# A change to a kernel

A Trainium2 kernel in raw Bass. Each change is traced through the code before it is run; then its result is given, and at the end why.

## The inputs

From the reference program:

~~~python
kernel_name = 'mk_adj_preln_d2_adj_r2_819f32'
~~~

The reference program's inputs, by name, type and shape:

~~~text
x: float32 [3327, 256]
adj: float32 [3327, 3327]
L0_gnn_W1: float32 [256, 64]
L0_gnn_W2: float32 [64, 64]
L0_gnn_W3: float32 [256, 64]
L0_gnn_U1: float32 [2, 256, 256]
L0_gnn_U2: float32 [2, 256, 256]
L0_gnn_U3: float32 [2, 256, 256]
L0_gnn_gamma: float32 [256]
L0_gnn_beta: float32 [256]
L1_gnn_weight: float32 [256, 256]
L1_gnn_bias: float32 [256]
L1_gnn_node_w: float32 [256, 1]
L1_gnn_edge_w: float32 [256, 256]
~~~

## The kernel

This version passes the check below. Parts that the changes do not touch are left out, as marked.

~~~python
from contextlib import ExitStack
import numpy as np
import concourse.bass as bass
from concourse import mybir
ALU = mybir.AluOpType
ACT = mybir.ActivationFunctionType
F32 = mybir.dt.float32
F16 = mybir.dt.float16
BF16 = mybir.dt.bfloat16
AX = mybir.AxisListType
P = 128
N = 3327
NT = -(-N // P)
NPAD = NT * P
D = 256
DA = 64
KC = D // P
# ... lines 18 to 23 stand in the diff
EPS = 1e-5
P_NUC = 0.9
NEG_BIG = -9000000000000000.0
BISECT = 19
LOG_STEP = 8.0
LEAST = 0.9 * (1 - P_NUC) / N
HROW = D + 1 + NT
TRIPLES = -(-NT // 3)
BEATS = 2 * BISECT + 2
MARGIN = 2.0 ** -19
PIECES = (0, 7, 14, 20, 26)
NPIECE = len(PIECES) - 1
class Own:
    def __init__(self, eng, sem):
        self.eng, self.sem, self.base, self.n = eng, sem, 0, 0
    def start(self, base):
        self.base, self.n = base, 0
    def link(self, ins):
        self.n += 1
        ins.then_inc(self.sem, 1)
        self.eng.wait_ge(self.sem, self.base + self.n)
def chunk_width(c):
    return min(CH, N - c * CH)
def group_blocks(q):
    return range(GRP * q, min(GRP * q + GRP, NT))
def program(nc, x, adjT, adjR, W1T, W2, W3, U1, U2, U3, gamma, beta, weight, bias, node_w, edge_w, ident_in, out):
    with ExitStack() as ctx:
        def scratch(name, shape):
            return nc.dram_tensor(name, shape, F32, kind="Internal").ap()
        h_d = scratch("h_d", (NT, P, D))
        sx_d = [scratch(f"sx{s}_d", (NT, P, D * (s + 1))) for s in range(2)]
# ... lines 55 to 61 stand in the diff
            return ctx.enter_context(nc.semaphore(name))
        sb = sb_in(ctx)
        ident = sb("ident", [P, P], F32)
        rinv = sb("rinv", [P, NT], F32)
        cinv = sb("cinv", [P, NT], F32)
        rsum = sb("rsum", [P, NT], F32)
        csum = sb("csum", [P, NT], F32)
        def spread(stat):
            return stat.unsqueeze(2).to_broadcast([P, NT, D])
        def normalize(own, act_in, act_out, v, sq, mean, var, root, inv, tmp):
            own.link(nc.vector.tensor_reduce(mean[:], v[:], AX.X, ALU.add))
            own.link(nc.vector.tensor_scalar(mean[:], mean[:], 1.0 / D, None, ALU.mult))
            nc.vector.tensor_tensor(v[:], v[:], spread(mean[:]), ALU.subtract).then_inc(act_in, 1)
            own.eng.wait_ge(act_in, 1)
            own.eng.wait_ge(act_out, 1)
            own.link(nc.vector.tensor_reduce(var[:], sq[:], AX.X, ALU.add))
            nc.vector.tensor_scalar(var[:], var[:], 1.0 / D, EPS, ALU.mult, ALU.add).then_inc(act_in, 1)
            own.eng.wait_ge(act_in, 2)
            own.eng.wait_ge(act_out, 2)
            own.link(nc.vector.reciprocal(inv[:], root[:]))
            own.link(nc.vector.tensor_tensor(tmp[:], inv[:], inv[:], ALU.mult))
            own.link(nc.vector.tensor_tensor(tmp[:], tmp[:], var[:], ALU.mult))
            own.link(nc.vector.tensor_scalar(tmp[:], tmp[:], -0.5, 1.5, ALU.mult, ALU.add))
            own.link(nc.vector.tensor_tensor(inv[:], inv[:], tmp[:], ALU.mult))
            own.link(nc.vector.tensor_tensor(v[:], v[:], spread(inv[:]), ALU.mult))
        def square_and_root(act, act_in, act_out, v, sq, var, root):
            act.wait_ge(act_in, 1)
            nc.scalar.activation(sq[:], v[:], ACT.Square).then_inc(act_out, 1)
            act.wait_ge(act_in, 2)
            nc.scalar.activation(root[:], var[:], ACT.Sqrt).then_inc(act_out, 1)
        with ExitStack() as l0:
            sb0 = sb_in(l0)
            qs = sb0("qs", [P, NPAD], F16)
            kh2 = sb0("kh2", [P, NPAD], F16)
            kl2 = sb0("kl2", [P, NPAD], F16)
            wq2 = sb0("wq2", [P, KC, P], F32)
            wk2 = sb0("wk2", [P, KC, P], F32)
            with ExitStack() as s0:
# ... lines 100 to 113 stand in the diff
            hth = sb1("hth", [P, KC, NPAD], F16)
            htl = sb1("htl", [P, KC, NPAD], F16)
            sup = sb1("sup", [P, NT, 2 * D], F16)
            natt = sb1("natt", [P, NT], F32)
            phase_mid(nc, sem, psum, sb_in, locals())
            phase_edges(nc, sem, psum, sb_in, locals())
def phase_h(nc, sem, psum, sb_in, env):
    x, W1T, W2, W3, ident_in = env["x"], env["W1T"], env["W2"], env["W3"], env["ident_in"]
    ident, hb, h_d = env["ident"], env["hb"], env["h_d"]
    qs, kh2, kl2, wq2, wk2 = (env[n] for n in ("qs", "kh2", "kl2", "wq2", "wk2"))
    with ExitStack() as c:
        sb = sb_in(c)
        xs = sb("xs", [P, NT, D], F32)
        xT = sb("xT", [P, 2, KC, P], F32)
        q16 = sb("q16", [P, 2, P], F16)
        w1t = sb("w1t", [DA, D], F32)
        w2 = sb("w2", [DA, DA], F32)
        sq = sb("sq", [P, NT, D], F32)
        mean, var, root, inv, tmp = (sb(n, [P, NT], F32) for n in ("mean0", "var0", "root0", "inv0", "tmp0"))
        loaded, consts, own_dve = sem("h_loaded"), sem("h_consts"), sem("h_own_dve")
        var_ready, root_ready = sem("h_var_ready"), sem("h_root_ready")
# ... lines 135 to 138 left out
        block = c.enter_context(nc.Block())
        @block.sync
        def _(sp):
            sp.dma_start(xs[:], x).then_inc(loaded, 16)
            sp.dma_start(ident[:], ident_in).then_inc(loaded, 16)
# ... lines 144 to 148 left out
            with sp.Fori(0, NPAIR) as m:
                for u in range(2):
                    sp.wait_ge(h_ready, 2 * m + u + 1)
                    sp.dma_start(h_d[bass.ds(2 * m + u, 1)].rearrange("a p d -> p (a d)"), flat(hb[:, bass.ds(2 * m + u, 1), 0:D])).then_inc(h_stored, 16)
            sp.wait_ge(h_stored, 16 * NT)
        @block.vector
        def _(dve):
            own = Own(dve, own_dve)
            dve.wait_ge(loaded, 96)
            nc.vector.memset(hb[:, :, D:D + 1], 1.0).then_inc(consts, 1)
            nc.vector.memset(hb[:, :, D + 1:HROW], 0.0).then_inc(consts, 1)
# ... lines 160 to 162 left out
            with dve.Fori(0, NPAIR) as m:
                for u in range(2):
                    t = 2 * m + u
                    own.start(base + PER * t)
                    nc.vector.tensor_scalar(flat(hb[:, bass.ds(t, 1), 0:D]), flat(xs[:, bass.ds(t, 1), :]), 0.0, None,
                                            ALU.max).then_inc(h_ready, 1)
                    cols = bass.ds(t * P, P)
                    dve.wait_ge(k_high, t + 1)
                    nc.vector.tensor_tensor(kl2[:, cols], psum[2][:, 0:P], kh2[:, cols], ALU.subtract)
                    dve.wait_ge(q_high, t + 1)
                    own.link(nc.vector.tensor_tensor(qs[DA:P, cols], psum[3][DA:P, 0:P], q16[DA:P, 0, :], ALU.subtract))
                    nc.vector.tensor_copy(qs[0:DA, cols], q16[0:DA, 0, :]).then_inc(qk_taken, 1)
        @block.scalar
        def _(act):
            act.wait_ge(w12_done, 1)
            for half in range(2):
                nc.scalar.activation(wq2[:, :, half * DA:(half + 1) * DA],
                                     psum[0][:, 0:KC * DA].rearrange("p (c n) -> p c n", c=KC), ACT.Copy).then_inc(w12_ready, 1)
            env["square_and_root"](act, var_ready, root_ready, xs, sq, var, root)
            act.sem_inc(qk_taken, 1)
            with act.Fori(0, NPAIR) as m:
                for u in range(2):
                    t = 2 * m + u
                    act.wait_ge(xt_done, t + 1)
                    nc.scalar.activation(xT[:, u], psum[1][:, 0:D].rearrange("p (c n) -> p c n", c=KC), ACT.Copy).then_inc(xt_ready, 1)
                    act.wait_ge(qk_done, t + 1)
                    nc.scalar.activation(kh2[:, bass.ds(t * P, P)], psum[2][:, 0:P], ACT.Copy).then_inc(k_high, 1)
                    act.wait_ge(qk_taken, 1 + t)
                    nc.scalar.activation(q16[:, 0, :], psum[3][:, 0:P], ACT.Copy).then_inc(q_high, 1)
        @block.tensor
        def _(pe):
# ... lines 194 to 199 left out
            for m in range(NPAIR):
                for u in range(2):
# ... lines 202 to 204 left out
                    for k in range(KC):
                        last = nc.tensor.transpose(psum[1][:, k * P:(k + 1) * P], hb[:, t, k * P:(k + 1) * P], ident[:])
                    last.then_inc(xt_done, 1)
                    pe.wait_ge(xt_ready, 1 + t + 1)
                    pe.wait_ge(qk_taken, 1 + t)
                    for w, bank in ((wk2, 2), (wq2, 3)):
                        for k in range(KC):
                            last = nc.tensor.matmul(psum[bank][:, 0:P], w[:, k, :], xT[:, u, k, :], start=(k == 0), stop=(k == KC - 1))
                    last.then_inc(qk_done, 1)
def due(b, start, stop, count):
    def before(x):
        return min(max(x - start, 0), stop - start) * count // (stop - start)
    return range(before(b), before(b + 1))
def roles(g):
    return [r for r in (0, 1, 2) if 3 * g + r < NT]
def load_order(g):
    return [r for r in (2, 0, 1) if r in roles(g)]
def home(g, r):
    return 3 * (g % 2) + (r + g // 2) % 3
def rate(it):
    if it + 1 < BISECT:
# ... lines 226 to 238 stand in the diff
        sb = sb_in(c)
        rows = sb(tag + "rows", [P, 6, NPAD], F32)
        dump = sb(tag + "dump", [P, N], BF16)
        adump = sb(tag + "adump", [P, N], BF16)
        slab = sb(tag + "slab", [P, NSLAB, 7, P], F32)
# ... lines 244 to 250 stand in the diff
        mean_rate = sb(tag + "mean_rate", [P, BISECT], F32)
        if s == 0:
            strip = sb("strip", [P, 2, 7 * P], F32)
            strip_in = [sem(f"strip_in{i}") for i in range(2)]
            parts = sb("parts", [P, NT, 1 + NT], F32)
        S = {n: sem(tag + n) for n in (
            "lg_done", "lg_free", "nb_ready", "exp_done", "w_ready", "rk_ready", "tr_done", "ev_done", "ax_done",
            "acc_free", "slab_used", "sa_free", "sx_stored", "col_done", "rows_zero", "rates", "a_eval", "a_begun", "a_base", "a_over", "a_sgn", "a_fac", "a_mid", "csum_done")}
        xa_stored = [sem(f"{tag}xa_stored{i}") for i in range(2)]
        slab_in = [sem(f"{tag}slab_in{i}") for i in range(NSLAB)]
        mass_done = [sem(f"{tag}mass{r}") for r in range(2)]
        begun, mid_ready, hit_ready = ([sem(f"{tag}{n}{r}") for r in range(2)] for n in ("begun", "mid", "hit"))
        def st(t, g, r):
            k = 3 * (g % 2) + r
            return t[:, k:k + 1]
        def row(g, r):
            return rows[:, home(g, r), 0:N]
        block = c.enter_context(nc.Block())
        @block.sync
        def _(sp):
            for i in range(NPIECE * NT):
                t, p = divmod(i, NPIECE)
# ... lines 273 to 275 left out
                sp.dma_start(slab[:, i % NSLAB, 0:n, :], adjT[t, :, PIECES[p]:PIECES[p + 1], :]).then_inc(slab_in[i % NSLAB], 16)
                if s == 0:
                    if i >= 2:
                        sp.wait_ge(S["slab_used"], i - 1)
                    sp.dma_start(strip[:, i % 2, 0:n * P], adjR[t, :, PIECES[p] * P:PIECES[p + 1] * P]).then_inc(strip_in[i % 2], 16)
# ... lines 281 to 286 left out
        def _(act):
# ... lines 288 to 292 left out
            def begin(g):
                act.wait_ge(S["exp_done"], LOADS.index((g, 2)) + 1)
                nc.scalar.activation(st(target, g, 2), st(Z, g, 2), ACT.Copy, scale=2.0 * P_NUC).then_inc(S["a_begun"], 1)
                nc.scalar.activation(st(mid, g, 2), st(Z, g, 2), ACT.Copy, scale=-LEAST * 2.0 ** LOG_STEP).then_inc(S["a_begun"], 1)
                act.wait_ge(S["a_begun"], 2 * (g + 1))
            def sides(g, n):
                nc.scalar.activation(base[:], st(mid, g, 2), ACT.Identity, scale=float(N), bias=st(target, g, 2)).then_inc(S["a_base"], 1)
            def settle(g, it):
                n = BISECT * g + it
                up, down = rate(it)
                last = -1.0 if it + 1 == BISECT else 1.0
                act.wait_ge(S["a_base"], n + 1)
                act.wait_ge(S["a_eval"], 2 * n + 1)
                nc.scalar.activation(over[:], cnt[:], ACT.Identity, scale=st(mid, g, 2), bias=base[:]).then_inc(S["a_over"], 1)
                act.wait_ge(S["a_over"], n + 1)
                act.wait_ge(S["a_eval"], 2 * n + 2)
                nc.scalar.activation(sgn[:], gap[:], ACT.Sign, scale=-2.0, bias=over[:]).then_inc(S["a_sgn"], 1)
                act.wait_ge(S["a_sgn"], n + 1)
                nc.scalar.activation(fac[:], sgn[:], ACT.Identity, scale=last * (down - up) / 2, bias=mean_rate[:, it:it + 1]).then_inc(S["a_fac"], 1)
                act.wait_ge(S["a_fac"], n + 1)
                nc.scalar.activation(st(mid, g, 2), st(mid, g, 2), ACT.Copy, scale=fac[:]).then_inc(S["a_mid"], 1)
                act.wait_ge(S["a_mid"], n + 1)
            def evacuate(n):
                w = P * len(group_blocks(n % NGRP))
                act.wait_ge(S["tr_done"], n + 1)
                if n >= 2:
                    act.wait_ge(S["ax_done"], n - 1)
                nc.scalar.activation(wT[:, n % 2, 0:w], psT[n % 2][:, 0:w], ACT.Copy).then_inc(S["ev_done"], 1)
            def attended(f):
                act.wait_ge(S["ax_done"], NGRP * (f + 1))
# ... lines 323 to 329 stand in the diff
            def swept(t):
                act.wait_ge(S["slab_used"], NPIECE * (t + 1))
# ... lines 332 to 339 stand in the diff
                if g >= 1:
                    quads = NGRP * len(roles(g - 1))
                    for n in due(b, 1, 1 + quads, quads):
                        evacuate(3 * NGRP * (g - 1) + n)
                    for n in due(b, 3, 3 + quads, quads):
                        if n % NGRP == NGRP - 1:
# ... lines 346 to 353 stand in the diff
                    if b in when:
                        exponent(3 * (g + 1) + when.index(b))
            act.wait_ge(S["rows_zero"], 1)
            for l in range(3):
                exponent(l)
            act.wait_ge(S["rates"], BISECT)
            for g in range(TRIPLES):
                if 2 in roles(g):
                    begin(g)
                for it in range(BISECT):
                    n = BISECT * g + it
                    if 2 in roles(g):
                        nc.scalar.activation(adump[:], row(g, 2), ACT.Sign, bias=st(mid, g, 2), accum_out=cnt[:]).then_inc(S["a_eval"], 1)
                        sides(g, n)
                    fill(g, 2 * it)
                    if 2 in roles(g):
                        act.wait_ge(S["a_eval"], 2 * n + 1)
                        nc.scalar.activation(adump[:], row(g, 2), ACT.Relu, bias=st(mid, g, 2), accum_out=gap[:]).then_inc(S["a_eval"], 1)
                    fill(g, 2 * it + 1)
                    if 2 in roles(g):
                        settle(g, it)
            for b in range(BEATS):
                fill(TRIPLES, b)
            act.wait_ge(S["sx_stored"], 16 * NT)
            for i in range(2):
                act.wait_ge(xa_stored[i], 16 * (NT // 2))
# ... lines 380 to 397 stand in the diff
                nc.vector.tensor_scalar(st(target, g, r), st(Z, g, r), P_NUC, None, ALU.mult).then_inc(begun[r], 1)
                nc.vector.tensor_scalar(st(mid, g, r), st(Z, g, r), LEAST * 2.0 ** LOG_STEP, None, ALU.mult).then_inc(begun[r], 1)
            def evaluate(g, it, r):
                n = BISECT * g + it
                if it == 0:
                    dve.wait_ge(begun[r], 2 * (g + 1))
                else:
                    dve.wait_ge(mid_ready[r], n)
                if n + r >= 1:
                    dve.wait_ge(mass_done[1 - r], n + r)
                nc.vector.scalar_tensor_tensor(out=dump[:], in0=row(g, r), scalar=st(mid, g, r), in1=row(g, r),
                                               op0=ALU.is_gt, op1=ALU.mult, accum_out=st(mass, g, r)).then_inc(mass_done[r], 1)
            def judge(g, it, r):
                n = BISECT * g + it
                up, down = rate(it)
                dve.wait_ge(mass_done[r], n + 1)
                nc.vector.tensor_scalar(st(hit, g, r), st(mass, g, r), st(target, g, r), up - down, ALU.is_ge, ALU.mult).then_inc(hit_ready[r], 1)
            def move(g, it, r):
                n = BISECT * g + it
                dve.wait_ge(hit_ready[r], n + 1)
                nc.vector.tensor_scalar(st(mid, g, r), st(hit, g, r), rate(it)[1], st(mid, g, r), ALU.add, ALU.mult).then_inc(mid_ready[r], 1)
            def cut(g, r):
                f = 3 * g + r
                if r == 2:
                    dve.wait_ge(S["a_mid"], BISECT * (g + 1))
                else:
                    dve.wait_ge(mid_ready[r], BISECT * (g + 1))
                nc.vector.scalar_tensor_tensor(out=row(g, r), in0=row(g, r), scalar=st(mid, g, r), in1=row(g, r),
                                               op0=ALU.is_gt, op1=ALU.mult,
                                               accum_out=kept[:, f % 6:f % 6 + 1]).then_inc(S["w_ready"], 1)
            def scale(f):
                dve.wait_ge(S["w_ready"], f + 1)
                if f >= 6:
# ... lines 431 to 440 stand in the diff
                for it in range(BISECT):
                    for r in range(2):
                        b = 2 * it + r
                        evaluate(g, it, r)
                        if it + r >= 1:
                            move(g, it + r - 1, 1 - r)
                        judge(g, it, r)
                        if g >= 1 and b == 2:
                            cut(g - 1, 2)
                        if g >= 1 and b == 3:
                            for q in roles(g - 1):
                                scale(3 * (g - 1) + q)
# ... lines 453 to 463 stand in the diff
            for q in roles(TRIPLES - 1):
                scale(3 * (TRIPLES - 1) + q)
            if s == 0:
                dve.wait_ge(S["col_done"], NT)
                nc.vector.tensor_reduce(csum[:], parts[:, :, 1:1 + NT].rearrange("p t j -> p j t"), AX.X, ALU.add).then_inc(S["csum_done"], 1)
                nc.vector.tensor_copy(rsum[:], parts[:, :, 0]).then_inc(S["csum_done"], 1)
                dve.wait_ge(S["csum_done"], 2)
# ... lines 471 to 493 stand in the diff
                    ins = nc.tensor.matmul(acc, slab[:, i % NSLAB, j - PIECES[p], :], s_op[:, j, 0:SN], start=False, stop=(j == NT - 1))
                if s == 0:
# ... lines 496 to 502 stand in the diff
                f, q = divmod(n, NGRP)
                g, r = DONE[f]
                if q == 0:
                    pe.wait_ge(S["w_ready"], f + 1)
                if n >= 2:
                    pe.wait_ge(S["ev_done"], n - 1)
                for k, j in enumerate(group_blocks(q)):
                    ins = nc.tensor.transpose(psT[n % 2][:, k * P:(k + 1) * P], rows[:, home(g, r), j * P:(j + 1) * P], ident[:])
# ... lines 511 to 525 stand in the diff
                    if g >= 1:
                        first = 3 * NGRP * (g - 1)
                        quads = NGRP * len(roles(g - 1))
                        for n in due(b, 0, quads, quads):
                            transposes(first + n)
                        for n in due(b, 1, 1 + quads, quads):
# ... lines 532 to 539 stand in the diff
def phase_between(nc, sem, psum, sb_in, env):
    U1, U2, U3 = env["U1"], env["U2"], env["U3"]
    ident, x2, xab, h_d, z_d = (env[n] for n in ("ident", "x2", "xab", "h_d", "z_d"))
    sx_d, xa_d, rinv, cinv, rsum, csum = (env[n] for n in ("sx_d", "xa_d", "rinv", "cinv", "rsum", "csum"))
    qs, kh2, kl2, wq2, wk2 = (env[n] for n in ("qs", "kh2", "kl2", "wq2", "wk2"))
    with ExitStack() as c:
        sb = sb_in(c)
        u12 = sb("b_u12", [P, KC, 2 * D], F32)
        u3 = sb("b_u3", [P, KC, D], F32)
        tin = sb("b_tin", [P, 2, 3, D], F32)
        xT = sb("b_xT", [P, 2, 2 * KC, P], F32)
        q16 = sb("b_q16", [P, P], F16)
        z = sb("b_z", [P, 2, D], F32)
        loaded, own_dve, own_sp = sem("b_loaded"), sem("b_own_dve"), sem("b_scales")
        t_in = [sem("b_tin0"), sem("b_tin1")]
        xt_done, xt_ready = sem("b_xt_done"), sem("b_xt_ready")
        qk_done, q_high, k_high, uz_done, z_ready, z_stored = (sem("b_" + n) for n in (
            "qk_done", "q_high", "k_high", "uz_done", "z_ready", "z_stored"))
        block = c.enter_context(nc.Block())
        @block.sync
        def _(sp):
# ... lines 561 to 563 left out
            with sp.Fori(0, NPAIR) as m:
                for u in range(2):
                    t = 2 * m + u
                    sp.wait_ge(z_ready, 1 + 2 * m)
                    for n, dram in enumerate((sx_d[0], xa_d[0], h_d)):
                        sp.dma_start(tin[:, u, n, :], dram[bass.ds(t, 1)].rearrange("a p d -> p (a d)")).then_inc(t_in[u], 16)
        @block.vector
        def _(dve):
            own = Own(dve, own_dve)
            own.link(nc.vector.tensor_scalar(csum[:], csum[:], 1.0, None, ALU.add))
            own.link(nc.vector.tensor_scalar(csum[:], csum[:], 1e-12, None, ALU.max))
            own.link(nc.vector.reciprocal(cinv[:], csum[:]))
            own.link(nc.vector.tensor_scalar(rsum[:], rsum[:], 1e-12, None, ALU.max))
            own.link(nc.vector.reciprocal(rinv[:], rsum[:]))
            PER = 5
            with dve.Fori(0, NPAIR) as m:
                for u in range(2):
# ... lines 581 to 583 left out
                    cols = bass.ds(t * P, P)
                    dve.wait_ge(t_in[u], 48 * (m + 1))
                    own.link(nc.vector.tensor_scalar(flat(x2[:, t1, 0:D]), tin[:, u, 0], rinv[:, t1], None, ALU.mult))
                    own.link(nc.vector.tensor_scalar(flat(x2[:, t1, D:2 * D]), tin[:, u, 0], cinv[:, t1], None, ALU.mult))
                    own.link(nc.vector.tensor_copy(flat(xab[:, t1, :]), tin[:, u, 1]))
                    dve.wait_ge(k_high, t + 1)
                    nc.vector.tensor_tensor(kl2[:, cols], psum[2][:, 0:P], kh2[:, cols], ALU.subtract)
                    dve.wait_ge(q_high, t + 1)
                    nc.vector.tensor_tensor(qs[DA:P, cols], psum[3][DA:P, 0:P], q16[DA:P, :], ALU.subtract)
                    nc.vector.tensor_copy(qs[0:DA, cols], q16[0:DA, :])
# ... lines 594 to 596 left out
                    own.link(nc.vector.scalar_tensor_tensor(out=z[:, u], in0=psum[4][:, 0:D], scalar=rinv[:, t1], in1=z[:, u],
                                                            op0=ALU.mult, op1=ALU.add))
                    nc.vector.scalar_tensor_tensor(out=z[:, u], in0=psum[4][:, D:2 * D], scalar=cinv[:, t1], in1=z[:, u],
                                                   op0=ALU.mult, op1=ALU.add).then_inc(z_ready, 1)
                    dve.wait_ge(z_ready, 1 + t + 1)
        @block.scalar
        def _(act):
            with act.Fori(0, NPAIR) as m:
                for u in range(2):
                    t = 2 * m + u
                    act.wait_ge(xt_done, t + 1)
                    nc.scalar.activation(xT[:, u], psum[1][:].rearrange("p (c n) -> p c n", n=P), ACT.Copy).then_inc(xt_ready, 1)
                    act.wait_ge(qk_done, t + 1)
                    nc.scalar.activation(kh2[:, bass.ds(t * P, P)], psum[2][:, 0:P], ACT.Copy).then_inc(k_high, 1)
                    act.wait_ge(z_ready, 1 + t)
                    nc.scalar.activation(q16[:], psum[3][:, 0:P], ACT.Copy).then_inc(q_high, 1)
# ... lines 613 to 616 left out
        def _(pe):
# ... lines 618 to 621 left out
            with pe.Fori(0, NPAIR) as m:
                for u in range(2):
# ... lines 624 to 626 left out
                    for n in range(2):
                        for k in range(KC):
                            b = n * KC + k
                            last = nc.tensor.transpose(psum[1][:, b * P:(b + 1) * P], tin[:, u, n, k * P:(k + 1) * P], ident[:])
# ... lines 631 to 633 left out
                    for w, bank in ((wk2, 2), (wq2, 3)):
                        for k in range(KC):
                            last = nc.tensor.matmul(psum[bank][:, 0:P], w[:, k, :], xT[:, u, KC + k, :], start=(k == 0), stop=(k == KC - 1))
# ... lines 637 to 644 left out
def phase_mid(nc, sem, psum, sb_in, env):
    U1, U2, U3 = env["U1"], env["U2"], env["U3"]
    ident, z_d, x1_d = env["ident"], env["z_d"], env["x1_d"]
    sx_d, xa_d, rinv, cinv = (env[n] for n in ("sx_d", "xa_d", "rinv", "cinv"))
    hth, htl, sup, natt = (env[n] for n in ("hth", "htl", "sup", "natt"))
    with ExitStack() as c:
        sb = sb_in(c)
# ... lines 652 to 677 left out
        block = c.enter_context(nc.Block())
        @block.sync
        def _(sp):
# ... lines 681 to 691 left out
            with sp.Fori(0, NPAIR) as m:
                for u in range(2):
                    t = 2 * m + u
                    sp.wait_ge(y_ready, 1 + 2 * m)
                    sp.dma_start(tin[:, u, 0:2, :].rearrange("p a d -> p (a d)"), flat(sx_d[1][bass.ds(t, 1)].rearrange("a p d -> p a d"))).then_inc(t_in[u], 16)
                    for n, dram in ((2, xa_d[1]), (3, z_d)):
# ... lines 698 to 702 left out
        def _(dve):
            own = Own(dve, own_dve)
            dve.wait_ge(loaded, 144)
            with dve.Fori(0, NPAIR) as m:
                for u in range(2):
# ... lines 708 to 714 left out
                    own.link(nc.vector.scalar_tensor_tensor(out=yt, in0=psum[4][:, 0:D], scalar=rinv[:, t1], in1=yt,
                                                            op0=ALU.mult, op1=ALU.add))
                    nc.vector.scalar_tensor_tensor(out=yt, in0=psum[4][:, D:2 * D], scalar=cinv[:, t1], in1=yt,
                                                   op0=ALU.mult, op1=ALU.add).then_inc(y_ready, 1)
# ... lines 719 to 722 left out
            own.link(nc.vector.tensor_tensor(y[:], y[:], gam[:].unsqueeze(1).to_broadcast(wide), ALU.mult))
# ... lines 724 to 730 left out
            with dve.Fori(0, NT) as t:
                t1 = bass.ds(t, 1)
                cols = bass.ds(t * P, P)
# ... lines 734 to 736 left out
                nc.vector.tensor_tensor(htl[:, :, cols], psum[2][:, 0:D].rearrange("p (c n) -> p c n", c=KC), hth[:, :, cols], ALU.subtract)
# ... lines 738 to 743 left out
            nc.vector.tensor_scalar(col[:, 1:2], col[:, 1:2], -1.0, None, ALU.mult).then_inc(na[3], 1)
            dve.wait_ge(na[5], 1)
            own.link(nc.vector.reciprocal(col[:, 2:3], col[:, 3:4]))
            own.link(nc.vector.tensor_scalar(natt[:], natt[:], col[:, 2:3], None, ALU.mult))
        @block.gpsimd
        def _(pool):
            pool.wait_ge(pr_taken, 1 + NT)
            nc.gpsimd.affine_select(out=natt[:], in_=natt_in[:], pattern=[[-P, NT]], base=N - 1, channel_multiplier=-1,
# ... lines 752 to 757 left out
        def _(act):
            with act.Fori(0, NT) as t:
                act.wait_ge(xt_done, t + 1)
                act.wait_ge(y_ready, 1 + t)
                nc.scalar.activation(xT[:, 0:4], psum[0][:].rearrange("p (c n) -> p c n", n=P), ACT.Copy)
                nc.scalar.activation(xT[:, 4:6], psum[1][:, 0:D].rearrange("p (c n) -> p c n", n=P), ACT.Copy).then_inc(xt_ready, 1)
            for n in range(2):
                env["square_and_root"](act, var_ready[n], root_ready[n], y, sq, var, root)
            with act.Fori(0, NT) as t:
                cols = bass.ds(t * P, P)
                act.wait_ge(ht_done, 1 + t + 1)
                nc.scalar.activation(hT[:], psum[1][:, 0:D].rearrange("p (c n) -> p c n", n=P), ACT.Copy).then_inc(ht_ready, 1)
                act.wait_ge(pr_done, t + 1)
                nc.scalar.activation(hth[:, :, cols], psum[2][:, 0:D].rearrange("p (c n) -> p c n", c=KC), ACT.Copy).then_inc(hi_ready, 1)
                nc.scalar.activation(flat(sup[:, bass.ds(t, 1), 0:D]), psum[3][:, 0:D], ACT.Copy).then_inc(hi_ready, 1)
# ... lines 773 to 775 left out
        def _(pe):
# ... lines 777 to 779 left out
            with pe.Fori(0, NPAIR) as m:
                for u in range(2):
# ... lines 782 to 784 left out
                    for n in range(3):
                        for k in range(KC):
                            b = n * KC + k
                            last = nc.tensor.transpose(psum[b // 4][:, (b % 4) * P:(b % 4 + 1) * P], tin[:, u, n, k * P:(k + 1) * P], ident[:])
# ... lines 789 to 798 left out
            with pe.Fori(0, NT) as t:
                pe.wait_ge(h2_ready, t + 1)
                pe.wait_ge(ht_ready, 1 + t)
                for k in range(KC):
                    last = nc.tensor.transpose(psum[1][:, k * P:(k + 1) * P], h2[:, k * P:(k + 1) * P], ident[:])
# ... lines 804 to 814 left out
def phase_edges(nc, sem, psum, sb_in, env):
    ident, adjR, x1_d, out = env["ident"], env["adjR"], env["x1_d"], env["out"]
    hth, htl, sup, natt = (env[n] for n in ("hth", "htl", "sup", "natt"))
    psL, psT, psA = psum[0:2], psum[2:4], psum[4:6]
    with ExitStack() as c:
        sb = sb_in(c)
# ... lines 821 to 824 left out
        wh = sb("e_wh", [P, 2, CH], F16)
        wl = sb("e_wl", [P, 2, CH], F16)
# ... lines 827 to 829 left out
        mx = sb("e_mx", [P, 2, NCH], F32)
        nb, den, fac = (sb("e_" + n, [P, 2], F32) for n in ("nb", "den", "fac"))
        S = {n: sem("e_" + n) for n in (
            "bias_in", "adj_in0", "adj_in1", "xr_in0", "xr_in1", "lg_done", "lg_free", "nb_ready", "exp_done", "w_ready",
# ... lines 834 to 840 left out
        block = c.enter_context(nc.Block())
        @block.sync
        def _(sp):
            def load(t, u):
                sp.dma_start(adj[:, u], flat(adjR[bass.ds(t, 1)].rearrange("a p d -> p a d"))).then_inc(S[f"adj_in{u}"], 16)
# ... lines 846 to 867 left out
        def _(pool):
            with pool.Fori(0, NT // 2) as m:
                for u in range(2):
# ... lines 871 to 873 left out
                    nc.gpsimd.tensor_tensor(em[:, u], em[:, u], adj[:, u], ALU.mult).then_inc(S["w_ready"], 1)
        @block.scalar
        def _(act):
            def exps(t, par):
                act.wait_ge(S["nb_ready"], t + 1)
                act.wait_ge(S["out_ready"], t + 1)
                nc.scalar.activation(em[:, par, 0:N], em[:, par, 0:N], ACT.Exp, bias=nb[:, par:par + 1],
                                     accum_out=den[:, par:par + 1]).then_inc(S["exp_done"], 1)
            def body(t, m, par, last):
                if not last:
                    exps(t + 1, 1 - par)
                for q in range(NGRP):
# ... lines 886 to 890 left out
                    nc.scalar.activation(wh[:, b, 0:w], psT[b][:, 0:w], ACT.Copy).then_inc(S["hi_done"], 1)
# ... lines 892 to 895 left out
        def _(dve):
            own = Own(dve, S["own_dve"])
            nc.vector.memset(em[:, :, N:NPAD], 0.0).then_inc(S["zero"], 1)
            PER = 3
            def penalty(t, par, m):
                dve.wait_ge(S[f"adj_in{par}"], 16 * (m + 1))
                if not isinstance(t, int):
                    dve.wait_ge(S["lg_done"], NCH * (t - 1))
                nc.vector.tensor_scalar(pen[:, par, 0:N], adj[:, par, 0:N], 0.0, NEG_BIG, ALU.is_le, ALU.mult).then_inc(S["pen_ready"], 1)
            def take(t, par):
                for ch in range(NCH):
                    b = (NCH * par + ch) % 2
                    w = chunk_width(ch)
                    dve.wait_ge(S["lg_done"], NCH * t + ch + 1)
                    nc.vector.tensor_scalar(em[:, par, ch * CH:ch * CH + w], psL[b][:, 0:w], 1.0, None, ALU.mult, ALU.max,
                                            accum_out=mx[:, par, ch:ch + 1]).then_inc(S["lg_free"], 1)
                dve.wait_ge(S["lg_free"], 2 + NCH * (t + 1))
                nc.vector.tensor_reduce(nb[:, par:par + 1], mx[:, par], AX.X, ALU.max, negate=True).then_inc(S["nb_ready"], 1)
            def body(t, m, par, last):
                own.start(1 + PER * t)
                if not last:
                    take(t + 1, 1 - par)
                for q in range(NGRP):
# ... lines 919 to 921 left out
                    nc.vector.tensor_tensor(wl[:, b, 0:w], psT[b][:, 0:w], wh[:, b, 0:w], ALU.subtract).then_inc(S["lo_done"], 1)
# ... lines 923 to 925 left out
                own.link(nc.vector.tensor_tensor(fac[:, par:par + 1], fac[:, par:par + 1], natt[:, bass.ds(t, 1)], ALU.mult))
# ... lines 927 to 930 left out
                nc.vector.scalar_tensor_tensor(out=o[:, par], in0=psA[par][:, 0:D], scalar=fac[:, par:par + 1], in1=xr[:, par],
                                               op0=ALU.mult, op1=ALU.add).then_inc(S["out_ready"], 1)
# ... lines 933 to 936 left out
            own.link(nc.vector.tensor_copy(identb[:], ident[:]))
            for u in range(2):
                penalty(u, u, 0)
            take(0, 0)
            tiles(dve, body)
        @block.tensor
        def _(pe):
            def scores(t, par):
                rows = bass.ds(t * P, P)
                pe.wait_ge(S["pen_ready"], t + 1)
                for ch in range(NCH):
                    b = (NCH * par + ch) % 2
                    w = chunk_width(ch)
                    cols = slice(ch * CH, ch * CH + w)
                    pe.wait_ge(S["lg_free"], NCH * t + ch + 1)
                    n = 0
                    for lhs, rhs in ((hth, hth), (hth, htl), (htl, hth)):
                        for k in range(KC):
                            ins = nc.tensor.matmul(psL[b][:, 0:w], lhs[:, k, rows], rhs[:, k, cols], start=(n == 0), stop=False)
                            n += 1
                    ins = nc.tensor.matmul(psL[b][:, 0:w], identb[:], pen[:, par, cols], start=False, stop=True)
                    ins.then_inc(S["lg_done"], 1)
            def body(t, m, par, last):
# ... lines 960 to 962 left out
                for q in range(NGRP + 1):
                    if q < NGRP:
                        b = (NGRP * par + q) % 2
                        pe.wait_ge(S["lo_done"], NGRP * t + q + 1)
                        for n, j in enumerate(group_blocks(q)):
                            ins = nc.tensor.transpose(psT[b][:, n * P:(n + 1) * P], em[:, par, j * P:(j + 1) * P], ident[:])
                        ins.then_inc(S["tr_done"], 1)
                    if q >= 1:
# ... lines 971 to 974 left out
                        acc = psA[par][:, 0:D]
                        for n, j in enumerate(group_blocks(q - 1)):
                            blk = slice(n * P, (n + 1) * P)
                            nc.tensor.matmul(acc, wh[:, b, blk], sup[:, j, 0:D], start=(j == 0), stop=False)
                            nc.tensor.matmul(acc, wh[:, b, blk], sup[:, j, D:2 * D], start=False, stop=False)
                            ins = nc.tensor.matmul(acc, wl[:, b, blk], sup[:, j, 0:D], start=False, stop=(j == NT - 1))
                        ins.then_inc(S["ax_done"], 1)
            pe.wait_ge(S["zero"], 1)
            for n in ("lg_free", "ax_done", "lo_done", "out_ready"):
# ... lines 984 to 987 left out
def kernel(**inputs):
# ... lines 989 to 992 left out
    x[:N] = a["x"]
    adj = np.zeros((NPAD, NPAD), a["adj"].dtype)
    adj[:N, :N] = a["adj"]
    def wide(v):
        return np.ascontiguousarray(np.broadcast_to(v[None, :], (P, v.shape[0])))
    arrays = {
        "x": np.ascontiguousarray(x.reshape(NT, P, D).transpose(1, 0, 2)),
        "adjT": np.ascontiguousarray(adj.reshape(NT, P, NT, P).transpose(0, 3, 2, 1)),
        "adjR": adj.reshape(NT, P, NPAD),
# ... lines 1002 to 1015 left out
    return np.ascontiguousarray(got.transpose(1, 0, 2)).reshape(NPAD, D)[:N]
~~~

## The check

Each version is built for the chip and then run in the instruction-level simulator with its race detector on. The run must end, and the outputs must be finite and agree with the reference within bounds. A version can fail by a data race, a semaphore race, a deadlock, NaN or inf, wrong values, a read of memory that it has not written, or a refusal by the build. The simulator fills memory that was never written with NaN and refuses most reads of bytes that still belong to an earlier tile.

## Change 1, to the kernel above

~~~diff
--- before.py
+++ after.py
@@ -18,6 +18,8 @@
 HALF = NT // 2
 CH = 512
 NCH = -(-N // CH)
+WIDE = 2 * CH
+NWIDE = -(-N // WIDE)
 NPAIR = NT // 2
 GRP = 4
 NGRP = -(-NT // GRP)
@@ -55,7 +57,8 @@
         xa_d = [scratch(f"xa{s}_d", (NT, P, D)) for s in range(2)]
         z_d = scratch("z_d", (NT, P, D))
         x1_d = scratch("x1_d", (P, NT, D))
-        psum = [ctx.enter_context(nc.psum_tensor(f"bank{b}", [P, CH], F32)) for b in range(8)]
+        wide_psum = ctx.enter_context(nc.psum_tensor("banks0to3", [P, 4, CH], F32))
+        psum = [wide_psum[:, b, :] for b in range(4)] + [ctx.enter_context(nc.psum_tensor(f"bank{b}", [P, CH], F32)) for b in range(4, 8)]
         def sb_in(stack):
             return lambda name, shape, dt: stack.enter_context(nc.sbuf_tensor(name, shape, dt))
         def sem(name):
@@ -100,14 +103,14 @@
                 sbs = sb_in(s0)
                 hb = sbs("hb", [P, NT, HROW], F32)
                 phase_h(nc, sem, psum, sb_in, locals())
-                layer_step(nc, sem, psum, sb_in, 0, qs, kh2, kl2, adjT, ident, hb, hb,
+                layer_step(nc, sem, psum, wide_psum, sb_in, 0, qs, kh2, kl2, adjT, ident, hb, hb,
                            sx_d[0], xa_d[0], rsum, csum, adjR)
             with ExitStack() as s1:
                 sbs = sb_in(s1)
                 x2 = sbs("x2", [P, NT, 2 * D], F32)
                 xab = sbs("xab", [P, NT, D], F32)
                 phase_between(nc, sem, psum, sb_in, locals())
-                layer_step(nc, sem, psum, sb_in, 1, qs, kh2, kl2, adjT, ident, x2, xab,
+                layer_step(nc, sem, psum, wide_psum, sb_in, 1, qs, kh2, kl2, adjT, ident, x2, xab,
                            sx_d[1], xa_d[1], rsum, csum)
         with ExitStack() as l1:
             sb1 = sb_in(l1)
@@ -226,13 +229,16 @@
         up = 2.0 ** (LOG_STEP / 2 ** (it + 1))
         return up, 1.0 / up
     return 1.0 - MARGIN, 2.0 ** (-LOG_STEP / 2 ** it) * (1.0 - MARGIN)
-def layer_step(nc, sem, psum, sb_in, s, qs, kh2, kl2, adjT, ident, s_op, a_op, sx_d, xa_d, rsum, csum, adjR=None):
+def wide_chunk(c):
+    return min(WIDE, N - c * WIDE)
+def layer_step(nc, sem, psum, wide_psum, sb_in, s, qs, kh2, kl2, adjT, ident, s_op, a_op, sx_d, xa_d, rsum, csum, adjR=None):
     SW = D * (s + 1)
     SN = SW + (1 - s)
     SX = NT if s == 0 else 0
     tag = f"s{s}_"
     NSLAB = 2 if s else 4
-    psL, psT, psA, psS = psum[0:2], psum[2:4], psum[4:6], psum[6:8]
+    psL = [wide_psum[:, 2 * i:2 * i + 2, :].rearrange("p b n -> p (b n)") for i in range(2)]
+    psT, psA, psS = psum[4:6], psum[6], psum[7]
     LOADS = [(g, r) for g in range(TRIPLES) for r in load_order(g)]
     DONE = [(g, r) for g in range(TRIPLES) for r in roles(g)]
     with ExitStack() as c:
@@ -244,7 +250,7 @@
         wT = sb(tag + "wT", [P, 2, CH], F32)
         sx_out = sb(tag + "sx_out", [P, SW], F32)
         xa_out = sb(tag + "xa_out", [P, 2, D], F32)
-        mx = sb(tag + "mx", [P, 6, NCH], F32)
+        mx = sb(tag + "mx", [P, 6, NWIDE], F32)
         nb, Z, target, mid, hit, mass, kept, rk = (
             sb(tag + n, [P, 6], F32) for n in ("nb", "Z", "target", "mid", "hit", "mass", "kept", "rk"))
         cnt, gap, base, over, sgn, fac = (sb(tag + n, [P, 1], F32) for n in ("cnt", "gap", "base", "over", "sgn", "fac"))
@@ -323,7 +329,7 @@
                 act.wait_ge(S["rk_ready"], f + 1)
                 if f >= 2:
                     act.wait_ge(xa_stored[f % 2], 16 * (f // 2))
-                nc.scalar.activation(xa_out[:, f % 2], psA[f % 2][:, 0:D], ACT.Copy, scale=rk[:, f % 6:f % 6 + 1]).then_inc(S["acc_free"], 1)
+                nc.scalar.activation(xa_out[:, f % 2], psA[:, 0:D], ACT.Copy, scale=rk[:, f % 6:f % 6 + 1]).then_inc(S["acc_free"], 1)
                 act.wait_ge(S["acc_free"], f + 1)
                 g, r = DONE[f]
                 act.dma_start(xa_d[3 * g + r], xa_out[:, f % 2]).then_inc(xa_stored[f % 2], 16)
@@ -332,8 +338,8 @@
                 if t >= 1:
                     act.wait_ge(S["sx_stored"], 16 * t)
                 if s == 0:
-                    nc.scalar.activation(parts[:, t, :], psS[t % 2][:, D:SN + NT], ACT.Copy).then_inc(S["col_done"], 1)
-                nc.scalar.activation(sx_out[:], psS[t % 2][:, 0:SW], ACT.Copy).then_inc(S["sa_free"], 1)
+                    nc.scalar.activation(parts[:, t, :], psS[:, D:SN + NT], ACT.Copy).then_inc(S["col_done"], 1)
+                nc.scalar.activation(sx_out[:], psS[:, 0:SW], ACT.Copy).then_inc(S["sa_free"], 1)
                 act.wait_ge(S["sa_free"], t + 1)
                 act.dma_start(sx_d[t], sx_out[:]).then_inc(S["sx_stored"], 16)
             def fill(g, b):
@@ -346,8 +352,9 @@
                             attended(3 * (g - 1) + n // NGRP)
                     if b == 2:
                         swept(3 * (g - 1) + len(roles(g - 1)) - 1)
-                for k in due(b, 12, 32, 2):
-                    if g < TRIPLES and k < len(roles(g)) - 1:
+                if g < TRIPLES and b in (17, 30):
+                    k = (17, 30).index(b)
+                    if k < len(roles(g)) - 1:
                         swept(3 * g + k)
                 if g + 1 < TRIPLES:
                     when = (20, 29, 37)[-len(roles(g + 1)):]
@@ -380,18 +387,18 @@
         @block.vector
         def _(dve):
             def take(n):
-                l, ch = divmod(n, NCH)
+                l, ch = divmod(n, NWIDE)
                 g, r = LOADS[l]
-                w = chunk_width(ch)
+                w = wide_chunk(ch)
                 if ch == 0 and g >= 2:
                     old = next(q for q in roles(g - 2) if home(g - 2, q) == home(g, r))
                     dve.wait_ge(S["tr_done"], NGRP * (3 * (g - 2) + old + 1))
                 dve.wait_ge(S["lg_done"], n + 1)
-                nc.vector.tensor_scalar(rows[:, home(g, r), ch * CH:ch * CH + w], psL[n % 2][:, 0:w], 1.0, None, ALU.mult, ALU.max,
+                nc.vector.tensor_scalar(rows[:, home(g, r), ch * WIDE:ch * WIDE + w], psL[n % 2][:, 0:w], 1.0, None, ALU.mult, ALU.max,
                                         accum_out=mx[:, home(g, r), ch:ch + 1]).then_inc(S["lg_free"], 1)
             def highest(l):
                 g, r = LOADS[l]
-                dve.wait_ge(S["lg_free"], NCH * (l + 1))
+                dve.wait_ge(S["lg_free"], NWIDE * (l + 1))
                 nc.vector.tensor_reduce(st(nb, g, r), mx[:, home(g, r)], AX.X, ALU.max, negate=True).then_inc(S["nb_ready"], 1)
             def begin(g, r):
                 dve.wait_ge(S["exp_done"], LOADS.index((g, r)) + 1)
@@ -431,10 +438,10 @@
                     dve.wait_ge(S["acc_free"], f - 5)
                 nc.vector.reciprocal(rk[:, f % 6:f % 6 + 1], kept[:, f % 6:f % 6 + 1]).then_inc(S["rk_ready"], 1)
             nc.vector.memset(rows[:, :, N:NPAD], 0.0).then_inc(S["rows_zero"], 1)
-            for n in range(3 * NCH):
+            for n in range(3 * NWIDE):
                 take(n)
-                if n % NCH == NCH - 1:
-                    highest(n // NCH)
+                if n % NWIDE == NWIDE - 1:
+                    highest(n // NWIDE)
             for g in range(TRIPLES):
                 for r in range(2):
                     begin(g, r)
@@ -453,11 +460,11 @@
                         if g + 1 < TRIPLES:
                             loads = len(roles(g + 1))
                             start = 35 - 9 * loads
-                            for n in due(b - 1, start, 35, NCH * loads):
-                                if n % NCH == NCH - 1:
-                                    highest(3 * (g + 1) + n // NCH)
-                            for n in due(b, start, 35, NCH * loads):
-                                take(3 * NCH * (g + 1) + n)
+                            for n in due(b - 1, start, 35, NWIDE * loads):
+                                if n % NWIDE == NWIDE - 1:
+                                    highest(3 * (g + 1) + n // NWIDE)
+                            for n in due(b, start, 35, NWIDE * loads):
+                                take(3 * NWIDE * (g + 1) + n)
                 cut(g, 0)
                 move(g, BISECT - 1, 1)
                 cut(g, 1)
@@ -471,23 +478,27 @@
         @block.tensor
         def _(pe):
             def logits(n):
-                l, ch = divmod(n, NCH)
+                l, ch = divmod(n, NWIDE)
                 g, r = LOADS[l]
                 t = 3 * g + r
-                w = chunk_width(ch)
+                w = wide_chunk(ch)
                 if n >= 2:
                     pe.wait_ge(S["lg_free"], n - 1)
-                cols = slice(ch * CH, ch * CH + w)
+                cols = slice(ch * WIDE, ch * WIDE + w)
                 lhs = qs[:, t * P:(t + 1) * P]
-                nc.tensor.matmul(psL[n % 2][:, 0:w], lhs, kh2[:, cols], start=True, stop=False)
-                nc.tensor.matmul(psL[n % 2][:, 0:w], lhs, kl2[:, cols], start=False, stop=True).then_inc(S["lg_done"], 1)
+                for o in range(0, w, CH):
+                    v = min(CH, w - o)
+                    part = slice(cols.start + o, cols.start + o + v)
+                    nc.tensor.matmul(psL[n % 2][:, o:o + v], lhs, kh2[:, part], start=True, stop=False)
+                    ins = nc.tensor.matmul(psL[n % 2][:, o:o + v], lhs, kl2[:, part], start=False, stop=True)
+                ins.then_inc(S["lg_done"], 1)
             def sweep(i):
                 t, p = divmod(i, NPIECE)
-                acc = psS[t % 2][:, 0:SN]
-                whole = psS[t % 2][:, 0:SN + SX]
+                acc = psS[:, 0:SN]
+                whole = psS[:, 0:SN + SX]
                 if p == 0:
-                    if t >= 2:
-                        pe.wait_ge(S["sa_free"], t - 1)
+                    if t >= 1:
+                        pe.wait_ge(S["sa_free"], t)
                     nc.tensor.matmul(whole, ident[:], s_op[:, t, 0:SN + SX], start=True, stop=False)
                 pe.wait_ge(slab_in[i % NSLAB], 16 * (i // NSLAB + 1))
                 for j in range(PIECES[p], PIECES[p + 1]):
@@ -496,7 +507,7 @@
                     pe.wait_ge(strip_in[i % 2], 16 * (i // 2 + 1))
                     for j in range(PIECES[p], PIECES[p + 1]):
                         k = j - PIECES[p]
-                        ins = nc.tensor.matmul(psS[t % 2][:, SN + j:SN + j + 1], strip[:, i % 2, k * P:(k + 1) * P], s_op[:, 0, D:SN],
+                        ins = nc.tensor.matmul(psS[:, SN + j:SN + j + 1], strip[:, i % 2, k * P:(k + 1) * P], s_op[:, 0, D:SN],
                                                start=False, stop=(j == NT - 1), skip_group_check=True)
                 ins.then_inc(S["slab_used"], 1)
             def transposes(n):
@@ -511,15 +522,15 @@
                 ins.then_inc(S["tr_done"], 1)
             def attend(n):
                 f, q = divmod(n, NGRP)
-                if q == 0 and f >= 2:
-                    pe.wait_ge(S["acc_free"], f - 1)
+                if q == 0 and f >= 1:
+                    pe.wait_ge(S["acc_free"], f)
                 pe.wait_ge(S["ev_done"], n + 1)
                 for k, j in enumerate(group_blocks(q)):
-                    ins = nc.tensor.matmul(psA[f % 2][:, 0:D], wT[:, n % 2, k * P:(k + 1) * P], a_op[:, j, 0:D],
+                    ins = nc.tensor.matmul(psA[:, 0:D], wT[:, n % 2, k * P:(k + 1) * P], a_op[:, j, 0:D],
                                            start=(j == 0), stop=(j == NT - 1))
                 ins.then_inc(S["ax_done"], 1)
             pe.wait_ge(S["rows_zero"], 1)
-            for n in range(3 * NCH):
+            for n in range(3 * NWIDE):
                 logits(n)
             for g in range(TRIPLES + 1):
                 for b in range(BEATS):
@@ -532,8 +543,8 @@
                             attend(first + n)
                     if g + 1 < TRIPLES:
                         loads = len(roles(g + 1))
-                        for n in due(b, 34 - 9 * loads, 34, NCH * loads):
-                            logits(3 * NCH * (g + 1) + n)
+                        for n in due(b, 34 - 9 * loads, 34, NWIDE * loads):
+                            logits(3 * NWIDE * (g + 1) + n)
                     if g < TRIPLES:
                         for i in due(b, 3, BEATS - 1, NPIECE * len(roles(g))):
                             sweep(3 * NPIECE * g + i)
~~~

### Trace

1. Hunks in order.
 - Constants: WIDE = 1024, NWIDE = ceil(3327/1024) = 4.
 - PSUM: one tensor [P, 4, 512] for banks 0-3, with `psum[0..3]` as views of it, and banks 4-7 allocated singly.
 - Calls and signature: `wide_psum` is passed to `layer_step`.
 - `psL`: two 1024-wide views. `psT` = banks 4, 5; `psA` = bank 6; `psS` = bank 7.
 - `mx`: [P, 6, 4].
 - ACT: `attended` and `swept` read the single banks. `fill` calls `swept` at beats 17 and 30, no longer by `due(b, 12, 32, 2)`.
 - DVE: `take`, `highest` and their counts use NWIDE.
 - PE: `logits` has an inner loop over banks, `sweep` waits `sa_free >= t`, `attend` waits `acc_free >= f`.

2. Wide views. `wide_psum[:, 2i:2i+2, :]` flattened is 1024 contiguous fp32, 4 KiB per partition. In `logits` the parts start at o = 0 and 512, each within one bank, so `start=True` clears a bank that holds only that part. For ch = 3, w = 3327 - 3072 = 255, giving one part. The last `ins` carries `lg_done`, and the Trainium skill (TensorE: Matmul & The Clock Gate) states that matmuls complete in program order, so both parts have landed. A VectorE read across two banks is allowed by the Trainium skill's advanced engine details.

3. Ring of `psL`. `logits(n)` waits `lg_free >= n - 1`, so take(n-2) has completed before its banks are rewritten. `take(n)` waits `lg_done >= n + 1`. `take` and `logits` use different bank pairs otherwise. `mx` columns 0..3 are all written before `highest(l)` waits `lg_free >= 4(l+1)`. Closed.

4. Do `highest` and `exponent` still line up? With 3 loads, `take` runs by due(b, 8, 35, 12): n = 3 falls at (b-7)*12 >= 108, b = 16, and `highest` at 17; n = 7 at 25, `highest` at 26; n = 11 at 34, `highest` at 35. ACT exponents are at 20, 29, 37. PE `logits` runs one beat ahead. These are the old beats for a finished row.

5. Does the single `psA` stall PE against ACT? For an ordinary g >= 1, PE beat b does transposes(b), then attend(b-1). ACT beat b does evacuate(b-1), then attended for n = b-3 when n % 7 == 6. PE attend(7) at beat 8 waits `acc_free` from ACT beat 9. Before that point ACT needs evacuate(8): `tr_done` from transposes(8), issued in PE beat 8 ahead of attend(7); and `ax_done >= 7` relative, from attend(6) at beat 7. Both are available. Then attended waits for `ax_done` 7 and `rk_ready` (DVE beat 3). PE is released. The second row repeats this with attend(14) at PE beat 15 and attended at ACT beat 16: evacuate(15) needs transposes(15), already issued. Bank 6 is reused only after `acc_free`, so no race either.

6. Does the single `psS` stall for triples with three roles? Sweeps run by due(b, 3, 39, 12): sweep i falls where b - 2 >= 3(i+1). So i = 3 is at beat 14, i = 4 at 17, i = 7 at 26, i = 8 at 29, i = 11 at 38. ACT swept(0) at beat 17 waits for `slab_used` 4 relative, met at PE beat 14. PE sweep 4 at beat 17 then waits for it. ACT reaches that call after evacuate(16), which needs transposes(16) from PE beat 16. Released.
 ACT swept(1) at beat 30 waits for sweep 7, PE beat 26. PE sweep 8 stops at beat 29 until then; ACT on its way does exponent at 29, fed by logits 7 (PE beat 24) and `highest` at 26. Released. The last row is swept at ACT beat 2 of the next triple, and PE sweep 0 there is at beat 5. Released. Triples 0..7 run.

7. The short triple. NT = 26, so TRIPLES = 9 and roles(8) = [0, 1] (blocks 24, 25). The sweep count is 4*2 = 8 over the same 36 beats: (b-2)*8 >= 36(i+1). So i = 0 is at beat 7, i = 1 at 11, i = 2 at 16 (13.5 rounded up gives 14, plus 2), i = 3 at 20, i = 4 at 25. Yet `if g < TRIPLES and b in (17, 30)` is fixed: at b = 17, k = 0 < len(roles(8)) - 1 = 1, so ACT calls swept(24) at beat 17.

8. What does swept(24) wait for? `act.wait_ge(S["slab_used"], NPIECE * (t + 1))` = 100. Sweep number 96 + 3 = 99 makes it 100, at PE beat 20. After PE beat 17 the count is 99. Can PE get from beat 18 to beat 20 while ACT is stopped in fill(8, 17)?

9. PE work in g = 8 also serves triple 7, which has three roles: quads = 21, first = 21*7 = 147. In fill(8, 17) ACT has done evacuate(147 + 16), since due(17, 1, 22, 21) is n = 16; `ev_done` = 147 + 17 = 164. PE beat 18: transposes(165) waits `ev_done >= 164`, met. Then attend(147 + 17 = 164) waits `pe.wait_ge(S["ev_done"], n + 1)` = 165. That increment is evacuate(164), which ACT issues in fill(8, 18), after the blocked call. PE stops at beat 18, two beats short of sweep 99.

10. Is there another source for either count? `slab_used` is incremented only by `sweep`, on PE; `ev_done` only by `evacuate`, on ACT. Both programs are unrolled Python loops with fixed order on an in-order instruction stream, so neither can pass its wait. Under the old placement swept(24) came at due(b, 12, 32, 2), beat 21, after ACT had issued evacuations through n = 20, so PE could reach beat 20. The cycle belongs to the new beat 17. SP's `slab_used` waits and DVE contribute nothing to either semaphore.

11. Remaining places. `psS` columns 0..282 in step 0 and 512 in step 1 fit one bank. `parts` reads 27 columns, as declared. The other phases use `psum[0..3]` views of [P, 512], each still a bank of its own, and lie in other blocks. No operand is illegal on the printed lines, and nothing in triples 0..7 produces a race or a wrong value.

12. Weighing. The forecast is a cycle in layer step 0, triple 8: ACT at beat 17 waits for `slab_used` 100, PE at beat 18 waits for `ev_done` 165, and each sits behind the other on every schedule. No other fault is met before it. The run should stop as a deadlock.

Verdict before the run: it deadlocks (chance of passing: 3 in 100).

### Result

The version deadlocked.

~~~text
DeadlockException: Deadlock detected!
simulate(): machine quiescent with 42 timeline(s) still parked — deadlock:
  core 0 I-10665: parked on SemWait { wait: SyncWait { sync_type: semaphore, id: 124, ant_name: Some("s0_ev_done"), wait_mode: sem_ge_imm, wait_value: Some(165), wait_reg: None }, receive_overhead_ns: 29 }
  core 0 I-10916: parked on SemWait { wait: SyncWait { sync_type: semaphore, id: 96, ant_name: Some("barrier_Pool_Activation_PE_DVE_SP_gather"), wait_mode: sem_ge_imm, wait_value: Some(4), wait_reg: None }, receive_overhead_ns: 8 }
[cut]
~~~

## Trying a fix

Step 9 found it: the message's `s0_ev_done` wait for 165 is attend(164) on PE, behind ACT's swept(24) at beat 17. The barrier wait for 4 is a block end. Triple 8 needs a beat between sweep 99 (PE beat 20) and sweep 100 (beat 25).

~~~diff
--- before.py
+++ after.py
@@ -353,8 +353,8 @@
                     if b == 2:
                         swept(3 * (g - 1) + len(roles(g - 1)) - 1)
-                if g < TRIPLES and b in (17, 30):
-                    k = (17, 30).index(b)
-                    if k < len(roles(g)) - 1:
-                        swept(3 * g + k)
+                if g < TRIPLES:
+                    beats = (17, 30) if len(roles(g)) == 3 else (21,)
+                    if b in beats:
+                        swept(3 * g + beats.index(b))
                 if g + 1 < TRIPLES:
                     when = (20, 29, 37)[-len(roles(g + 1)):]
~~~

At beat 21 ACT has issued evacuate(167), which needs transposes(167) from PE beat 20. Sweep 99 on that beat follows attend(166), fed by evacuate(166). Count 100 therefore arrives, and `sa_free` 25 comes before PE beat 25. Row 25 is still swept at beat 2 of the closing pass. Triples 0 to 7 keep 17 and 30. The remaining risk lies in layer step 1 and the later phases, which the failed run never reached. Chance of passing: 90 in 100.

The patched version passed the check.

The run confirms that the cycle is gone in the simulator, and that both layer steps and the later phases pass; the patched version was not run on a chip. The patch cures the fault: only triple 8 moves, to beat 21, and the wide `psL`, single `psA` and single `psS` all stay. The try's "needs a beat between sweep 99 (PE beat 20) and sweep 100 (beat 25)" is too strict. By the code any ACT beat from 20 to 37 of triple 8 would serve: from beat 20 on, evacuate(166) is issued ahead of the call, and after evacuate(167) at beat 21 PE needs nothing more from ACT in triple 8 but `sa_free` 25, for which sweep 100 simply waits, so that count need not come before PE beat 25. "The barrier wait for 4 is a block end" is only likely, since no printed line shows that barrier.

## Why change 1 failed

The rule comes from the code: a wait may not stand ahead of an increment, later in the same instruction stream, that the wait's own producer needs first. Before the change, `due(b, 12, 32, 2)` put the `swept` call of the short triple at beat 21, behind the evacuations that PE needed to reach the fourth sweep. A chip would hang too, since both waits are real semaphore waits in fixed instruction streams (not run).

The trace in hindsight. Steps 7 to 9 decided it, and they hold: the fixed beat against two roles, then the two waits that face each other. ACT's side of the cycle is derived from the code, since the printed part of the message does not show it. The pass of the patched version supports, in the simulator, steps 2 to 6 on the wide `psL` views and the single `psA` and `psS`, which it keeps. Steps 4 and 6 take the waits of `exponent` from lines left out, and of SP's `slab_used` waits in step 10 only the one ahead of the `strip` load is printed; the cycle of steps 7 to 9 rests on printed lines.

To carry over. When a call that waits for another engine moves to another beat of a fixed schedule, recompute the producer's beats for the short last group as well. The number of buffers does not matter here: the wait for `slab_used` 100 at beat 17 would close the same cycle with two `psS` banks. Check that the evacuating engine's wait can be met before any increment that it issues later is needed.
